# A change to a kernel

A Trainium2 kernel in Tile for eight cores. Each change is traced through the code before it is run; then its result is given, and at the end why.

## The inputs

From the reference program:

~~~python
kernel_name = 'mk_metaformer_d2_conv_nchw256_c907f2'
~~~

The reference program's inputs, by name, type and shape, before any split over the cores:

~~~text
x: bfloat16 [1, 256, 64, 64]
L0_conv_w_qkv: bfloat16 [768, 256]
L0_conv_w_proj: bfloat16 [256, 256]
L0_conv_temperature: bfloat16 [8, 1, 1]
L0_ffn_router_w: bfloat16 [8, 256]
L0_ffn_w1: bfloat16 [8, 256, 256]
L0_ffn_b1: bfloat16 [8, 256]
L0_ffn_w2: bfloat16 [8, 256, 256]
L0_ffn_b2: bfloat16 [8, 256]
L1_conv_theta_w: bfloat16 [128, 256]
L1_conv_theta_b: bfloat16 [128]
L1_conv_phi_w: bfloat16 [128, 256]
L1_conv_phi_b: bfloat16 [128]
L1_conv_g_w: bfloat16 [128, 256]
L1_conv_g_b: bfloat16 [128]
L1_conv_wz_w: bfloat16 [256, 128]
L1_conv_wz_b: bfloat16 [256]
L1_ffn_Wg: bfloat16 [256, 8]
L1_ffn_bg: bfloat16 [8]
L1_ffn_W1: bfloat16 [8, 256, 1024]
L1_ffn_b1: bfloat16 [8, 1024]
L1_ffn_W2: bfloat16 [8, 1024, 256]
L1_ffn_b2: bfloat16 [8, 256]
~~~

## The kernel

This version passes the check below. Parts that the changes do not touch are left out, as marked.

~~~python
import math
import concourse.bass as bass
import concourse.tile as tile
from concourse import mybir
from concourse.kernels.custom_comms.mesh import tile_mesh_allgather_device, tile_mesh_alltoall_device
F32 = mybir.dt.float32
BF = mybir.dt.bfloat16
ACT = mybir.ActivationFunctionType
ALU = mybir.AluOpType
AX = mybir.AxisListType
LOGIT_CAP = 32.0
GROUPS = [list(range(8))]
def input_shard_spec():
    return {"x": (None, None, ("core_a", "core_b", "hbm"), None)}
def kernel(tc, ins, outs):
    nc = tc.nc
    out = outs[0]
    xd = ins["x"][:, :, :, :].rearrange("a (k p) h w -> p (a k) (h w)", p=128)
    from contextlib import ExitStack
    with ExitStack() as es, ExitStack() as pa:
        const = es.enter_context(tc.sbuf_pool(name="const", bufs=1))
        wpool = es.enter_context(tc.sbuf_pool(name="wts", bufs=1))
# ... lines 23 to 30 left out
        xown = kq.tile([128, 2, 512], BF, name="xown")
        nc.sync.dma_start(out=xown[:], in_=xd)
        wq_n = st_.tile([128, 6, 256], BF, name="wq_n")
        wsrc = ins["L0_conv_w_qkv"][:, :].rearrange("(j p) c -> p j c", p=128)
        nc.scalar.dma_start(out=wq_n[:, 0:4], in_=wsrc[:, 0:4])
        temp = const.tile([128, 8], BF, name="temp")
        nc.sync.dma_start(out=temp[:], in_=ins["L0_conv_temperature"][:, :, :].rearrange("h a b -> (a b) h").to_broadcast([128, 8]))
        nc.scalar.dma_start(out=wq_n[:, 4:6], in_=wsrc[:, 4:6])
        wlate = kq.tile([128, 2, 256], BF, name="wlate")
        def nat(name, shape, src):
            t = wpool.tile(shape, BF, name=name)
            nc.sync.dma_start(out=t[:], in_=src)
            return t
# ... lines 44 to 59 left out
        ident = const.tile([128, 128], BF, name="ident")
# ... lines 61 to 63 left out
        qm = [kq.tile([128, 4, 512], BF, name=f"qm{i}") for i in range(2)]
        dummy = st_.tile([128, 512], BF, name="dummy")
        nc.vector.memset(dummy[:], 0.0)
        invn = const.tile([128, 1], BF, name="invn")
        nc.vector.memset(invn[:], 1.0 / 256.0)
        ones_row = const.tile([1, 128], BF, name="ones_row")
        nc.vector.memset(ones_row[:], 1.0)
        blk = const.tile([128, 4], BF, name="blk")
# ... lines 72 to 76 left out
        lnb = const.tile([128, 1], F32, name="lnb")
        nc.vector.memset(lnb[:], 18.0 * math.log(2.0))
        identd = const.tile([128, 2, 2, 64], BF, name="identd")
        identf = const.tile([128, 128], F32, name="identf")
        nc.gpsimd.tensor_copy(out=identf[:], in_=ident[:])
        tmx = const.tile([1, 2], F32, name="tmx")
# ... lines 83 to 86 left out
        big = const.tile([1, 1], mybir.dt.int32, name="big")
        nc.gpsimd.tensor_scalar(out=big[:], in0=tmx[:, 0:1], scalar1=LOGIT_CAP * LOGIT_CAP, scalar2=None, op0=ALU.is_gt)
        x0 = act.tile([128, 4, 256], BF, name="x0")
        projT = wpool.tile([128, 2, 256], BF, name="projT")
        routT = wpool.tile([128, 2, 8], F32, name="routT")
        thT_w = wpool.tile([128, 2, 128], BF, name="thT_w")
        phT_w = wpool.tile([128, 2, 128], BF, name="phT_w")
        gT_w = wpool.tile([128, 2, 128], BF, name="gT_w")
        wzT = wpool.tile([128, 256], BF, name="wzT")
        b1b = wpool.tile([128, 64], F32, name="b1b")
        b1a = wpool.tile([128, 16], F32, name="b1a")
        thbf = wpool.tile([128, 1], F32, name="thbf")
        phbf = wpool.tile([128, 1], F32, name="phbf")
        nc.gpsimd.tensor_copy(out=thbf[:], in_=thb[:])
        nc.gpsimd.tensor_copy(out=phbf[:], in_=phb[:])
        x2 = act.tile([128, 4, 256], F32, name="x2")
        cb0 = act.tile([128, 4, 8], F32, name="cb0")
        cbT0 = act.tile([8, 4, 128], BF, name="cbT0")
        thT0 = act.tile([128, 4, 2, 128], BF, name="thT0")
        aps = pa.enter_context(tc.psum_pool(name="aps", bufs=1))
        mps = pa.enter_context(tc.psum_pool(name="mps", bufs=1))
        sup = ExitStack()
        ups = sup.enter_context(tc.psum_pool(name="ups", bufs=1))
        def al_m(shape, dt):
            return mps.tile(shape, dt, name="m")
        kmine = [kq.tile([128, 256], BF, name=f"kmine{i}") for i in range(4)]
        qsend = [kq.tile([128, 8, 2, 32], BF, name=f"qsend{i}") for i in range(4)]
        vmine = kq.tile([128, 4, 4, 2, 33], BF, name="vmine")
        kall = [kq.tile([128, 8, 256], BF, name=f"kall{i}") for i in range(4)]
        qall = [kq.tile([128, 8, 64], BF, name=f"qall{i}") for i in range(4)]
        vall = [kq.tile([128, 8, 264], BF, name=f"vall{i}") for i in range(4)]
        nc.gpsimd.memset(vmine[:].rearrange("p a t h d -> p (a t h) d")[:, :, 32:33], 1.0)
        xsq = st_.tile([128, 2, 512], BF, name="xsq")
        wsum = kq.tile([128, 6], F32, name="wsum")
        wq_c = st_.tile([128, 6, 256], BF, name="wq_c")
        wTk = kq.tile([128, 2, 256], BF, name="wTk")
        wTv = st_.tile([128, 2, 256], BF, name="wTv")
        wTq = kq.tile([128, 2, 4, 128], BF, name="wTq")
        junk = st_.tile([128, 256], BF, name="junk")
        wslot = {2: "ua", 0: "ub", 4: "ue", 5: "uf", 3: "ue", 1: "ud"}
        def wmean(j, on_act):
            if on_act:
                nc.scalar.activation(out=junk[:], in_=wq_n[:, j], func=ACT.Copy, scale=1.0 / 256.0, accum_out=wsum[:, j:j + 1])
            else:
                nc.vector.tensor_reduce(out=wsum[:, j:j + 1], in_=wlate[:, j // 2] if j in (1, 3) else wq_n[:, j], axis=AX.X, op=ALU.add)
                nc.vector.tensor_scalar(out=wsum[:, j:j + 1], in0=wsum[:, j:j + 1], scalar1=1.0 / 256.0, scalar2=None, op0=ALU.mult)
        def wtrans(j, late=False):
# ... lines 134 to 136 left out
            pt = al_m(sh_, F32) if late else ups.tile(sh_, F32, name=wslot[j])
# ... lines 138 to 146 left out
            (nc.vector.tensor_copy if late else nc.scalar.copy)(out=dst, in_=pt[:])
        def late_qk():
            for j in (3, 1):
                wmean(j, False)
                yield
                yield True
                wtrans(j, True)
                yield True
        def stat_mm(i, sr):
            for tb in range(4):
                for k in range(2):
                    nc.tensor.matmul(out=st[:, i, tb:tb + 1], lhsT=sr[:, k, tb * 128:(tb + 1) * 128], rhs=invn[:],
                                     start=(k == 0), stop=(k == 1))
        mean = st_.tile([128, 2, 4], F32, name="mean")
        m2 = st_.tile([128, 4], F32, name="m2")
        var = st_.tile([128, 4], F32, name="var")
        veps = kq.tile([128, 6, 2, 2], F32, name="veps")
        lnv = st_.tile([128, 4], F32, name="lnv")
        rstd = st_.tile([128, 4], F32, name="rstd")
        def stats():
            nc.vector.tensor_copy(out=mean[:], in_=st[:])
            nc.vector.tensor_tensor(out=m2[:], in0=mean[:, 0], in1=mean[:, 0], op=ALU.mult)
            nc.vector.scalar_tensor_tensor(out=var[:], in0=mean[:, 1], scalar=1e-6, in1=m2[:], op0=ALU.add, op1=ALU.subtract)
            nc.vector.tensor_scalar(out=veps[:, 0:2], in0=var[:].rearrange("p (h t) -> p t h", h=2).unsqueeze(3).to_broadcast([128, 2, 2, 2]),
                                    scalar1=1e-24, scalar2=None, op0=ALU.mult)
            nc.vector.tensor_scalar(out=veps[:, 2:6].rearrange("p t a b -> p t (a b)"), in0=var[:].unsqueeze(2).to_broadcast([128, 4, 4]),
                                    scalar1=1e-24, scalar2=None, op0=ALU.mult)
        def qk_mm(p, i, o):
            if i == 0:
                for hf in range(2):
                    for k in range(2):
                        nc.tensor.matmul(out=o[64 * hf:64 * hf + 64], lhsT=wTk[:, k, 64 * p:64 * p + 64],
                                         rhs=xown[:, k, hf * 256:(hf + 1) * 256], start=(k == 0), stop=(k == 1))
            else:
                for k in range(2):
                    nc.tensor.matmul(out=o, lhsT=wTq[:, k, p], rhs=xown[:, k, (i - 1) * 256:i * 256], start=(k == 0), stop=(k == 1))
        def qk_ss(i, sq, ss):
            for t2 in range(2):
                nc.tensor.matmul(out=ss[:, 2 * i + t2], lhsT=sq[:, i, t2 * 128:(t2 + 1) * 128], rhs=blk[:], start=True, stop=True)
        def qk_floor(ss):
            ssc = prep.tile([128, 6, 4], F32, name="ssc")
            nc.vector.tensor_tensor(out=ssc[:], in0=ss, in1=veps[:].rearrange("p t a b -> p t (a b)"), op=ALU.max)
            return ssc
        def qk_ln(ssc):
            nc.scalar.activation(out=ssc[:], in_=ssc[:], func=ACT.Ln, scale=2.0 ** 36)
        def qk_exp(ssc):
            rn = prep.tile([128, 6, 4], F32, name="rnk")
            nc.scalar.activation(out=rn[:], in_=ssc[:], func=ACT.Exp, scale=-0.5, bias=lnb[:])
            return rn
        def qk_rnx(p, i, rn):
            rnx = prep.tile([128, 2, 4, 32], BF, name=f"rnx{i}")
            if i == 1:
                tq = temp[:, 2 * p:2 * p + 2].unsqueeze(1).to_broadcast([128, 8, 2])
                nc.vector.tensor_tensor(out=rn[:, 2:6].rearrange("p t (a h) -> p (t a) h", a=2),
                                        in0=rn[:, 2:6].rearrange("p t (a h) -> p (t a) h", a=2), in1=tq, op=ALU.mult)
            nc.vector.tensor_copy(out=rnx[:], in_=rn[:, 2 * i:2 * i + 2].unsqueeze(3).to_broadcast([128, 2, 4, 32]))
            return rnx
        def qk_bc(p, i, rnx, raw, o):
            for t2 in range(2):
                nc.tensor.matmul(out=o[:, t2 * 128:(t2 + 1) * 128], lhsT=rnx[:, t2].rearrange("p h d -> p (h d)"), rhs=ident[:], start=True, stop=True)
            if i == 0:
                nc.vector.tensor_tensor(out=kmine[p][:], in0=o, in1=raw[:, 0], op=ALU.mult)
            else:
                nc.vector.tensor_tensor(out=qsend[p][:, :, :, 16 * (i - 1):16 * i].rearrange("p r j g -> p g r j"),
                                        in0=o.rearrange("p (g r j) -> p g r j", r=8, j=2),
                                        in1=raw[:, i].rearrange("p (g r j) -> p g r j", r=8, j=2), op=ALU.mult)
        def ksend(p):
            tile_mesh_allgather_device(tc, kall[p][:], kmine[p][:], "R p f -> S p R f", replica_groups=GROUPS, stream=f"k{p}")
        def qsend_(p):
            tile_mesh_alltoall_device(tc, qall[p][:], qsend[p][:].rearrange("p r j g -> p r (j g)"), replica_groups=GROUPS, stream=f"q{p}")
        def vsend(p):
            tile_mesh_allgather_device(tc, vall[p][:], vmine[:, p].rearrange("p t h d -> p (t h d)"), "R p f -> S p R f",
                                       replica_groups=GROUPS, stream=f"v{p}")
        def qmask(p):
            for rg in range(4):
                nc.vector.tensor_copy(out=qm[p % 2][32 * rg:32 * rg + 32, rg].rearrange("p (j s g) -> p j s g", j=2, s=8),
                                      in_=qall[p][32 * rg:32 * rg + 32].rearrange("p s (j g) -> p j s g", j=2))
        def qk_gen(p):
            sq = prep.tile([128, 3, 256], BF, name="ksq")
            raw = prep.tile([128, 3, 256], BF, name="kraw")
            for i in range(3):
                o = al_m([128, 256], F32)
                qk_mm(p, i, o[:])
                nc.vector.tensor_copy(out=raw[:, i], in_=o[:])
                nc.vector.tensor_tensor(out=sq[:, i], in0=raw[:, i], in1=raw[:, i], op=ALU.mult)
                yield i < 2
            yield True
            ss = al_m([128, 6, 4], F32)
            for i in range(3):
                qk_ss(i, sq, ss)
            ssc = qk_floor(ss[:])
            yield
            yield
            qk_ln(ssc)
            yield
            rn = qk_exp(ssc)
            yield
            rx = [qk_rnx(p, i, rn) for i in range(3)]
            yield
            yield True
            for i in range(3):
                o = al_m([128, 256], F32)
                qk_bc(p, i, rx[i], raw, o[:])
                if i == 0:
                    ksend(p)
                yield i < 2
            qsend_(p)
            vsend(p)
        def tr(dst, srcs, n=128):
            pt = al_m([128, len(srcs), n], BF)
            for i, s_ in enumerate(srcs):
                nc.tensor.transpose(out=pt[:, i], in_=s_, identity=ident[:n, :n])
            nc.vector.tensor_copy(out=dst, in_=pt[:])
        def late_weights():
            for j in range(2):
                tr(projT[:, :, j * 128:(j + 1) * 128], [wp_n[:, j, k * 128:(k + 1) * 128] for k in range(2)])
                yield True
            tr(routT[:], [rt_n[:, k * 128:(k + 1) * 128] for k in range(2)], n=8)
            yield True
            tr(b1a[:].unsqueeze(1), [b1a_n[:]], n=16)
            yield True
            for p in range(4):
                pt = al_m([128, 2, 128], BF)
                for j in range(2):
                    for k in range(2):
                        nc.tensor.transpose(out=pt[64 * j:64 * j + 64, k], in_=xown[:, k, j * 256 + p * 64:j * 256 + p * 64 + 64],
                                            identity=ident[:])
                nc.vector.tensor_copy(out=x0[:, p].rearrange("p (k c) -> p k c", k=2), in_=pt[:])
                yield True
            for d, s_ in ((thT_w, th_n), (phT_w, ph_n), (gT_w, g_n)):
                tr(d[:], [s_[:, k * 128:(k + 1) * 128] for k in range(2)])
                yield True
            tr(wzT[:].rearrange("p (j c) -> p j c", j=2), [wz_n[:, j] for j in range(2)])
            yield True
            tr(b1b[:].unsqueeze(1), [b1b_n[:]], n=64)
        with tc.manual_schedule(engines={mybir.EngineType.PE, mybir.EngineType.Activation, mybir.EngineType.DVE}):
            nc.scalar.preload_act_table_set("natural_log_exp_and_others")
            dm = ups.tile([128, 512], F32, name="ud")
# ... lines 285 to 295 left out
            sq0 = prep.tile([128, 3, 256], BF, name="ksq")
            raw0 = prep.tile([128, 3, 256], BF, name="kraw")
            ss0 = al_m([128, 6, 4], F32)
            kr = ups.tile([128, 256], F32, name="uc")
            qr = ups.tile([128, 2, 256], F32, name="ud")
# ... lines 301 to 320 left out
            kb = ups.tile([128, 256], F32, name="ua")
            qk_bc(0, 0, rx0[0], raw0, kb[:])
            ksend(0)
            qb_ = ups.tile([128, 2, 256], F32, name="ub")
# ... lines 325 to 335 left out
            for t2 in range(2):
                vp = (ups if t2 else aps).tile([128, 2, 256], F32, name="uc" if t2 else "av")
# ... lines 338 to 340 left out
                        nc.tensor.matmul(out=vp[:, i], lhsT=xown[:, k, tb * 128:(tb + 1) * 128], rhs=wTv[:, k],
                                         start=(k == 0), stop=(k == 1))
                for i in range(2):
                    tb = t2 * 2 + i
                    nc.scalar.activation(out=vmine[:, :, tb, :, 0:32], in_=vp[:, i].rearrange("p (a h d) -> p a h d", a=4, h=2),
                                         func=ACT.Copy, scale=rstd[:, tb:tb + 1])
            vsend(0)
        sup.close()
        sps = pa.enter_context(tc.psum_pool(name="sps", bufs=3))
        w1a = wpool.tile([128, 8, 2, 256], BF, name="w1a")
        w2a = wpool.tile([128, 8, 2, 256], BF, name="w2a")
        w1b = wpool.tile([128, 8, 2, 1024], BF, name="w1b")
        w2b = wpool.tile([128, 8, 8, 256], BF, name="w2b")
        for w in (w1a, w2a, w1b, w2b):
            nc.gpsimd.tensor_copy(out=w[0:1, :, 0, 0], in_=vall[0][0:1, :, 0])
        nc.gpsimd.tensor_copy(out=wlate[0:1, :, 0:4], in_=vall[0][0:1, 0:2, 0:4])
        nc.sync.dma_start(out=wlate[:], in_=wsrc[:, 1:4:2])
        nc.sync.dma_start(out=w1a[:], in_=ins["L0_ffn_w1"][:, :, :].rearrange("e (k p) h -> p e k h", p=128))
        nc.sync.dma_start(out=w2a[:], in_=ins["L0_ffn_w2"][:, :, :].rearrange("e (k p) h -> p e k h", p=128))
        w1s = ins["L1_ffn_W1"][:, :, :].rearrange("e (k p) h -> p e k h", p=128)
        w2s = ins["L1_ffn_W2"][:, :, :].rearrange("e (k p) h -> p e k h", p=128)
        for e in range(8):
            nc.sync.dma_start(out=w1b[:, e], in_=w1s[:, e])
            nc.sync.dma_start(out=w2b[:, e], in_=w2s[:, e])
        sst.close()
        hc = es.enter_context(tc.sbuf_pool(name="hc", bufs=1))
        cbB = [hc.tile([128, 8, 128], BF, name=f"cbB{p}") for p in range(3)]
        hpre = [hc.tile([128, 16, 128], BF, name=f"hpre{p}") for p in range(3)]
        attn = [act.tile([128, 4, 64], BF, name=f"attn{p}") for p in range(4)]
        def gating(lg, cb, full, tanh):
            n = lg.shape[1]
            lgs = bp.tile([128, n, 8], F32, name="lgs")
            nc.vector.tensor_copy(out=lgs[:], in_=lg)
            m8 = bp.tile([128, n, 8], F32, name="m8")
            for tb in range(n):
                nc.vector.max(out=m8[:, tb], in_=lgs[:, tb])
            d = bp.tile([128, n, 8], F32, name="d_")
            if tanh:
                hm = bp.tile([128, n, 1], F32, name="hm")
                nc.vector.tensor_tensor(out=hm[:], in0=m8[:, :, 0:1], in1=m8[:, :, 1:2], op=ALU.add)
                nc.vector.scalar_tensor_tensor(out=d[:], in0=hm[:].to_broadcast([128, n, 8]), scalar=-0.5, in1=lgs[:], op0=ALU.mult, op1=ALU.add)
            else:
                nc.vector.tensor_tensor(out=d[:], in0=lgs[:], in1=m8[:, :, 0:1].to_broadcast([128, n, 8]), op=ALU.subtract)
            mk = bp.tile([128, n, 8], F32, name="mk")
            nc.vector.tensor_tensor(out=mk[:], in0=lgs[:], in1=m8[:, :, 1:2].to_broadcast([128, n, 8]), op=ALU.is_ge)
            yield
            yield
            ex = bp.tile([128, n, 8], F32, name="ex")
            nc.scalar.activation(out=ex[:], in_=d[:], func=ACT.Tanh if tanh else ACT.Exp)
            yield
            if tanh:
                nc.vector.tensor_scalar(out=ex[:], in0=ex[:], scalar1=0.5, scalar2=0.5, op0=ALU.mult, op1=ALU.add)
                if not full:
                    nc.vector.tensor_tensor(out=cb, in0=mk[:], in1=ex[:], op=ALU.mult)
                    return
            nc.vector.tensor_tensor(out=mk[:], in0=mk[:], in1=ex[:], op=ALU.mult)
            sm = bp.tile([128, n], F32, name="sm")
            nc.vector.tensor_reduce(out=sm[:], in_=mk[:], axis=AX.X, op=ALU.add)
            if tanh:
                nc.vector.tensor_scalar(out=sm[:], in0=sm[:], scalar1=1e-12, scalar2=None, op0=ALU.max)
            else:
                z = bp.tile([128, n], F32, name="z")
                nc.vector.tensor_reduce(out=z[:], in_=ex[:], axis=AX.X, op=ALU.add)
                nc.vector.scalar_tensor_tensor(out=sm[:], in0=z[:], scalar=1e-12, in1=sm[:], op0=ALU.mult, op1=ALU.max)
            rs = bp.tile([128, n, 1], F32, name="rs")
            nc.vector.reciprocal(out=rs[:, :, 0], in_=sm[:])
            nc.vector.tensor_tensor(out=cb, in0=mk[:], in1=rs[:].to_broadcast([128, n, 8]), op=ALU.mult)
        def ln_stats(src, mv):
            bst = bp.tile([128, 6], F32, name="bnst")
            nc.vector.bn_stats(out=bst[:], in_=src)
            nc.vector.bn_aggr(out=mv, in_=bst[:])
        def ln_rstd(rstd_, mv, eps):
            ve = bp.tile([128, 4, 1], F32, name="lnve")
            n = rstd_.shape[1]
            nc.vector.tensor_scalar(out=ve[:, 0:n], in0=mv[:, :, 1:2], scalar1=eps, scalar2=None, op0=ALU.add)
            yield
            yield
            nc.scalar.activation(out=ve[:, 0:n], in_=ve[:, 0:n], func=ACT.Ln)
            yield
            nc.scalar.activation(out=rstd_, in_=ve[:, 0:n], func=ACT.Exp, scale=-0.5)
            yield
        def run_to(g_, n):
            for _ in range(n):
                next(g_)
        def run(g_):
            for _ in g_:
                pass
        def block_front(p, al):
            pr = al([128, 256], F32)
            for j in range(2):
                for kk in range(2):
                    nc.tensor.matmul(out=pr[64 * j:64 * j + 64], lhsT=attn[p][:, 2 * j + kk], rhs=projT[:, kk], start=(kk == 0), stop=(kk == 1))
            x1 = bp.tile([128, 256], F32, name="x1")
            nc.vector.tensor_tensor(out=x1[:], in0=pr[:], in1=x0[:, p], op=ALU.add)
            mv = bp.tile([128, 1, 2], F32, name="mv")
            ln_stats(x1[:], mv[:, 0])
            rs_ = bp.tile([128, 1, 1], F32, name="lnr")
            yield from ln_rstd(rs_[:], mv[:], 1e-5)
            th = bp.tile([128, 256], F32, name="th")
            nc.vector.tensor_scalar(out=th[:], in0=x1[:], scalar1=mv[:, 0, 0:1], scalar2=rs_[:, 0], op0=ALU.subtract, op1=ALU.mult)
            nc.gpsimd.tensor_tensor(out=x2[:, p], in0=x1[:], in1=th[:], op=ALU.add)
            yield True
            tp = al([128, 2, 128], F32)
            t32 = bp.tile([128, 2, 128], F32, name="t32")
            for k in range(2):
                nc.tensor.transpose(out=tp[:, k], in_=th[:, k * 128:(k + 1) * 128], identity=identf[:])
                if k == 0:
                    yield True
            nc.vector.tensor_copy(out=thT0[:, p], in_=tp[:])
            nc.vector.tensor_copy(out=t32[:], in_=tp[:])
            yield
            yield True
            lg = al([128, 1, 8], F32)
            for k in range(2):
                nc.tensor.matmul(out=lg[:, 0], lhsT=t32[:, k], rhs=routT[:, k], start=(k == 0), stop=(k == 1))
            yield from gating(lg[:], cb0[:, p:p + 1], True, p == 3)
            yield
        def block_h(p, al, direct):
            for g in range(4 if direct else 8):
                n = 4 if direct else 2
                hp_ = al([128, n, 128], F32)
                for i in range(n):
                    em = n * g + i
                    e, m = em // 2, em % 2
                    for k in range(2):
                        nc.tensor.matmul(out=hp_[:, i], lhsT=w1a[:, e, k, m * 128:(m + 1) * 128], rhs=thT0[:, p, k], start=(k == 0), stop=(k == 1))
                nc.vector.tensor_tensor(out=hpre[p][:, n * g:n * g + n], in0=hp_[:],
                                        in1=b1a[:, n * g:n * g + n].unsqueeze(2).to_broadcast([128, n, 128]), op=ALU.add)
                yield True
        def block_cb(p, al):
            cbx = bp.tile([128, 8, 128], BF, name="cbx")
            nc.vector.tensor_copy(out=cbx[:], in_=cb0[:, p].unsqueeze(2).to_broadcast([128, 8, 128]))
            yield True
            for q in range(4):
                cp = al([128, 2, 128], F32)
                for i in range(2):
                    nc.tensor.matmul(out=cp[:, i], lhsT=cbx[:, 2 * q + i], rhs=ident[:], start=True, stop=True)
                nc.vector.tensor_copy(out=cbB[p][:, 2 * q:2 * q + 2], in_=cp[:])
                yield True
            ct = al([8, 128], F32)
            nc.tensor.transpose(out=ct[:], in_=cb0[:, p], identity=identf[:])
            nc.vector.tensor_copy(out=cbT0[:, p], in_=ct[:])
            yield True
        def block_in_attention(p):
            yield from block_front(p, al_m)
            queue.append(block_h(p, al_m, False))
            queue.append(block_cb(p, al_m))
        def block_y(p, al, act_done):
            hv = hpre[p][:].rearrange("p (e m) t -> p e m t", m=2)
            if not act_done:
                nc.scalar.activation(out=hpre[p][:], in_=hpre[p][:], func=ACT.Gelu)
            yield
            for m in range(2):
                nc.vector.tensor_tensor(out=hv[:, :, m], in0=hv[:, :, m], in1=cbB[p][:], op=ALU.mult)
            y = al([128, 256], F32)
            nc.tensor.matmul(out=y[:], lhsT=cbT0[:, p], rhs=b2a[:], start=True, stop=False)
            for em in range(16):
                nc.tensor.matmul(out=y[:], lhsT=hpre[p][:, em], rhs=w2a[:, em // 2, em % 2], start=False, stop=(em == 15))
            nc.vector.tensor_tensor(out=x2[:, p], in0=y[:], in1=x2[:, p], op=ALU.add)
        units = [(p, r, t2, hf, hh) for p in range(4) for r in range(8) for t2 in range(2) for hf in range(2) for hh in range(2)]
        batches = [units[u:u + 2] for u in range(0, len(units), 2)]
        avs = {}
        queue = [qk_gen(1), late_qk(), late_weights(), qk_gen(2), qk_gen(3)]
        uses_pe = {}
        def emit_s(b):
            us = batches[b]
            s = sps.tile([128, 2, 512], F32, name="s")
            for x_, (p, r, t2, hf, hh) in enumerate(us):
                rg = 64 * hf + 32 * hh
                if r + t2 + rg == 0:
                    qmask(p)
                nc.tensor.matmul(out=s[:, x_], lhsT=kall[p][:, r, t2 * 128:(t2 + 1) * 128], rhs=qm[p % 2][:, rg // 32], start=True, stop=True)
            pt = pp.tile([128, 2, 512], BF, name="p")
            nc.scalar.activation(out=pt[:, 0:len(us)], in_=s[:, 0:len(us)], func=ACT.Exp)
            return pt
        def emit_av(b, pt):
            for x_, (p, r, t2, hf, hh) in enumerate(batches[b]):
                first = r + t2 + hf + hh == 0
                if first:
                    avs[0] = aps.tile([128, 2, 4, 33], F32, name="av")
                av = avs[0]
                last = r == 7 and t2 + hf == 2
                vv = vall[p][:, r].rearrange("p (t h d) -> p t h d", t=4, h=2)[:, hf * 2 + t2, hh]
                for qb in range(4):
                    nc.tensor.matmul(out=av[:, hh, qb], lhsT=pt[:, x_, qb * 128:(qb + 1) * 128], rhs=vv,
                                     start=(first and qb == 0), stop=last, skip_group_check=True)
                if last and hh == 1:
                    rc = bp.tile([128, 2, 4], F32, name="rc")
                    nc.vector.reciprocal(out=rc[:], in_=av[:, :, :, 32])
                    for h2 in range(2):
                        nc.vector.tensor_tensor(out=attn[p][:, :, h2 * 32:(h2 + 1) * 32], in0=av[:, h2, :, 0:32],
                                                in1=rc[:, h2].unsqueeze(2).to_broadcast([128, 4, 32]), op=ALU.mult)
                    if p < 3:
                        queue.append(block_in_attention(p))
        with tc.manual_schedule(engines={mybir.EngineType.PE, mybir.EngineType.Activation}):
            ptiles = {b: emit_s(b) for b in range(3)}
            for b in range(len(batches)):
                if b + 3 < len(batches):
                    ptiles[b + 3] = emit_s(b + 3)
                emit_av(b, ptiles.pop(b))
                busy = False
                for g_ in queue[0:2]:
                    pe = uses_pe.get(g_, True)
                    if pe and busy:
                        continue
                    busy |= pe
                    r_ = next(g_, "end")
                    if r_ == "end":
                        queue.remove(g_)
                    uses_pe[g_] = bool(r_)
            while queue:
                run(queue.pop(0))
        def guarded_attention():
            for p in range(4):
                qmask(p)
                qp = qm[p % 2]
                av = aps.tile([128, 2, 4, 33], F32, name="av")
                for hh in range(2):
                    nmb = bp.tile([128, 4], BF, name="g_nmb")
                    for qb in range(4):
                        mx = bp.tile([128, 8], F32, name="g_mx")
                        for hf in range(2):
                            for r in range(0, 8, 4):
                                s = sps.tile([128, 2, 512], F32, name="s")
                                for i in range(2):
                                    nc.tensor.matmul(out=s[:, i], lhsT=qp[:, 2 * hf + hh, qb * 128:(qb + 1) * 128],
                                                     rhs=kall[p][:, r + 2 * i:r + 2 * i + 2].rearrange("p r t -> p (r t)"), start=True, stop=True)
                                c = 2 * hf + r // 4
                                nc.vector.tensor_reduce(out=mx[:, c:c + 1], in_=s[:].rearrange("p a b -> p (a b)"), axis=AX.X, op=ALU.max)
                        nc.vector.tensor_reduce(out=nmb[:, qb:qb + 1], in_=mx[:, 0:4], axis=AX.X, op=ALU.max, negate=True)
                    nrow = bp.tile([1, 512], BF, name="g_nrow")
                    np_ = al_m([1, 512], F32)
                    for qb in range(4):
                        nc.tensor.matmul(out=np_[:, qb * 128:(qb + 1) * 128], lhsT=nmb[:, qb:qb + 1], rhs=ident[:], start=True, stop=True)
                    nc.vector.tensor_copy(out=nrow[:], in_=np_[:])
                    for u in range(32):
                        r, t2, hf = u // 4, (u // 2) % 2, u % 2
                        if hf == 0:
                            s = sps.tile([128, 2, 512], F32, name="s")
                            pt = pp.tile([128, 2, 512], BF, name="p")
                        nc.tensor.matmul(out=s[:, hf], lhsT=kall[p][:, r, t2 * 128:(t2 + 1) * 128], rhs=qp[:, 2 * hf + hh], start=True, stop=False)
                        nc.tensor.matmul(out=s[:, hf], lhsT=ones_row[:], rhs=nrow[:], start=False, stop=True)
                        if hf == 0:
                            continue
                        nc.scalar.activation(out=pt[:], in_=s[:], func=ACT.Exp)
                        vv = vall[p][:, r].rearrange("p (t h d) -> p t h d", t=4, h=2)
                        for hf in range(2):
                            for qb in range(4):
                                nc.tensor.matmul(out=av[:, hh, qb], lhsT=pt[:, hf, qb * 128:(qb + 1) * 128], rhs=vv[:, hf * 2 + t2, hh],
                                                 start=(hh == 0 and u == 1 and hf == 0 and qb == 0), stop=(u == 31 and hf == 1), skip_group_check=True)
                rc = bp.tile([128, 2, 4], F32, name="rc")
                nc.vector.reciprocal(out=rc[:], in_=av[:, :, :, 32])
                for h2 in range(2):
                    nc.vector.tensor_tensor(out=attn[p][:, :, h2 * 32:(h2 + 1) * 32], in0=av[:, h2, :, 0:32],
                                            in1=rc[:, h2].unsqueeze(2).to_broadcast([128, 4, 32]), op=ALU.mult)
                if p < 3:
                    for g_ in (block_front(p, al_m), block_h(p, al_m, False), block_cb(p, al_m)):
                        run(g_)
        need_max = nc.values_load(big[0:1, 0:1], min_val=0, max_val=1)
        with tc.If(need_max > 0):
            guarded_attention()
        pa.close()
        with ExitStack() as pb:
            ps = pb.enter_context(tc.psum_pool(name="ps", bufs=4))
            hp = pb.enter_context(tc.psum_pool(name="hp", bufs=4))
            hbs = ExitStack()
            hb = hbs.enter_context(tc.sbuf_pool(name="hb", bufs=2, side="right"))
            the_p = hbs.enter_context(tc.sbuf_pool(name="the_p", bufs=3, side="right"))
            cvs = ExitStack()
            cv = cvs.enter_context(tc.sbuf_pool(name="cv", bufs=1, side="right"))
            t1 = pb.enter_context(tc.sbuf_pool(name="t1", bufs=1))
            cbB.append(cv.tile([128, 8, 128], BF, name="cbB3"))
            hpre.append(cv.tile([128, 16, 128], BF, name="hpre3"))
            def al_p(shape, dt):
                return ps.tile(shape, dt, name="ps")
            def al_h(shape, dt):
                return hp.tile(shape, dt, name="h")
            def to_ch(dst, src, dt, idn, pool, also=None):
                for k in range(2):
                    pt = pool([128, 4, 2, 64], dt)
                    for p in range(4):
                        nc.tensor.transpose(out=pt[:, p].rearrange("p j i -> p (j i)"), in_=src[:, p, k * 128:(k + 1) * 128], identity=idn)
                    for i, d in enumerate([dst] if also is None else [dst, also]):
                        dv = d[:, k].rearrange("p (j b i) -> p j b i", j=2, b=4)
                        (nc.vector.tensor_copy if i == 0 else nc.scalar.copy)(out=dv, in_=pt[:].rearrange("p b j i -> p j b i"))
            mhalf = t1.tile([128, 1], F32, name="mhalf")
            nc.gpsimd.memset(mhalf[:], -0.5)
            iota = t1.tile([128, 1024], mybir.dt.float16, name="iota")
            tri = t1.tile([128, 128], BF, name="tri")
            ones_sq = t1.tile([128, 128], BF, name="ones_sq")
            iota_i = cv.tile([128, 1024], mybir.dt.int32, name="iota_i")
# ... lines 632 to 634 left out
            wgf = t1.tile([128, 2, 8], F32, name="wgf")
            nc.gpsimd.tensor_copy(out=wgf[:], in_=wg[:])
            wgc = t1.tile([128, 2, 8], F32, name="wgc")
            nc.gpsimd.affine_select(out=tri[:], in_=ones_sq[:], compare_op=ALU.is_gt, fill=0.0, base=0, pattern=[[1, 128]], channel_multiplier=-1)
            with tc.manual_schedule(engines={mybir.EngineType.Activation, mybir.EngineType.PE, mybir.EngineType.DVE}):
                for p in range(3):
                    nc.scalar.activation(out=hpre[p][:], in_=hpre[p][:], func=ACT.Gelu)
                def hmul(p, m):
                    hv = hpre[p][:].rearrange("p (e m) t -> p e m t", m=2)
                    nc.vector.tensor_tensor(out=hv[:, :, m], in0=hv[:, :, m], in1=cbB[p][:], op=ALU.mult)
                mv4 = t1.tile([128, 4, 2], F32, name="mv4")
                def y_mm(p):
                    y = ps.tile([128, 256], F32, name="ps")
                    nc.tensor.matmul(out=y[:], lhsT=cbT0[:, p], rhs=b2a[:], start=True, stop=False)
                    for m in range(2):
                        for e in range(8):
                            nc.tensor.matmul(out=y[:], lhsT=hpre[p][:, 2 * e + m], rhs=w2a[:, e, m], start=False, stop=(m == 1 and e == 7))
                    return y
                def y_add(p, y):
                    nc.vector.tensor_tensor(out=x2[:, p], in0=y[:], in1=x2[:, p], op=ALU.add)
                    ln_stats(x2[:, p], mv4[:, p])
                def h3(g):
                    hp_ = al_h([128, 4, 128], F32)
                    for i in range(4):
                        em = 4 * g + i
                        for k in range(2):
                            nc.tensor.matmul(out=hp_[:, i], lhsT=w1a[:, em // 2, k, (em % 2) * 128:(em % 2 + 1) * 128], rhs=thT0[:, 3, k],
                                             start=(k == 0), stop=(k == 1))
                    for i in range(4):
                        nc.scalar.activation(out=hpre[3][:, 4 * g + i], in_=hp_[:, i], func=ACT.Gelu, bias=b1a[:, 4 * g + i:4 * g + i + 1])
# ... lines 665 to 671 left out
                x1 = bp.tile([128, 256], F32, name="x1")
                nc.vector.tensor_tensor(out=x1[:], in0=pr[:], in1=x0[:, 3], op=ALU.add)
                mv = bp.tile([128, 1, 2], F32, name="mv")
                ln_stats(x1[:], mv[:, 0])
                ve = bp.tile([128, 1], F32, name="ve3")
                nc.vector.tensor_scalar(out=ve[:], in0=mv[:, 0, 1:2], scalar1=1e-5, scalar2=None, op0=ALU.add)
                rs_ = bp.tile([128, 1], F32, name="rs3")
# ... lines 679 to 681 left out
                th3 = bp.tile([128, 256], F32, name="th")
# ... lines 683 to 685 left out
                t32 = bp.tile([128, 2, 128], F32, name="t32")
# ... lines 687 to 703 left out
                cbx = bp.tile([128, 8, 128], BF, name="cbx")
# ... lines 705 to 720 left out
                rs4 = t1.tile([128, 4, 1], F32, name="rs4")
                xhb = cv.tile([128, 4, 256], BF, name="xhb")
                xhT = cv.tile([128, 2, 512], BF, name="xhT")
                px = t1.tile([128, 2, 2, 2, 64], BF, name="px")
                xp = t1.tile([128, 2, 2, 2, 32], BF, name="xp")
                def xh(h):
                    run(ln_rstd(rs4[:, 2 * h:2 * h + 2], mv4[:, 2 * h:2 * h + 2], 1e-6))
                    for p in (2 * h, 2 * h + 1):
                        nc.vector.tensor_scalar(out=xhb[:, p], in0=x2[:, p], scalar1=mv4[:, p, 0:1], scalar2=rs4[:, p], op0=ALU.subtract, op1=ALU.mult)
                def pool_half(h):
                    for k in range(2):
                        pt = al_p([128, 2, 2, 64], BF)
                        for i in range(2):
                            nc.tensor.transpose(out=pt[:, i].rearrange("p j i -> p (j i)"), in_=xhb[:, 2 * h + i, k * 128:(k + 1) * 128], identity=ident[:])
                        (nc.scalar.copy if k else nc.vector.tensor_copy)(
                            out=xhT[:, k].rearrange("p (j b i) -> p j b i", j=2, b=4)[:, :, 2 * h:2 * h + 2], in_=pt[:].rearrange("p b j i -> p j b i"))
                    xv = xhT[:].rearrange("p k (j b w two) -> p k j b w two", j=2, b=2, two=2)
                    for j in range(2):
                        nc.vector.tensor_tensor(out=px[:, :, j, h], in0=xv[:, :, j, h, :, 0], in1=xv[:, :, j, h, :, 1], op=ALU.max)
                    nc.vector.tensor_tensor(out=xp[:, :, :, h], in0=px[:, :, :, h, 0:32], in1=px[:, :, :, h, 32:64], op=ALU.max)
# ... lines 741 to 746 left out
                mine = t1.tile([128, 256], BF, name="mine")
                xpf = xp[:].rearrange("p k j h w -> p k (j h w)")
                pph = [ps.tile([128, 128], F32, name="ps") for _ in range(2)]
# ... lines 750 to 755 left out
                every = cv.tile([128, 8, 128], BF, name="every")
                gall = cv.tile([128, 8, 128], BF, name="gall")
                tile_mesh_allgather_device(tc, every[:], mine[:, 0:128], "R p f -> S p R f", replica_groups=GROUPS, stream="ph")
                tsend = t1.tile([128, 8, 64], BF, name="tsend")
                tp = ps.tile([128, 512], F32, name="ps")
# ... lines 761 to 764 left out
                tq = t1.tile([128, 8, 64], BF, name="tq")
# ... lines 766 to 769 left out
                x4 = t1.tile([128, 4, 256], F32, name="x4")
                rsp = t1.tile([128, 4, 2], F32, name="rsp")
# ... lines 772 to 776 left out
                cm = ps.tile([128, 8], F32, name="ps")
# ... lines 778 to 781 left out
                def hi_lo(name, src, shape):
                    t = t1.tile([128, 2] + shape, BF, name=name)
                    nc.vector.tensor_copy(out=t[:, 0], in_=src)
                    nc.vector.tensor_tensor(out=t[:, 1], in0=src, in1=t[:, 0], op=ALU.subtract)
                    return t
                wgx = hi_lo("wgx", wgc[:], [2, 8])
                cw = ps.tile([128, 8], F32, name="ps")
# ... lines 789 to 792 left out
                g1 = cv.tile([128, 8, 129], BF, name="g1")
                nc.gpsimd.memset(g1[:, :, 128:129], 1.0)
                nc.gpsimd.tensor_copy(out=g1[:, :, 0:128], in_=gall[:])
                x4T = t1.tile([128, 4, 2, 128], F32, name="x4T")
                lga = t1.tile([128, 4, 8], F32, name="lga")
                def x4_t(p):
                    pt = ps.tile([128, 2, 128], F32, name="ps")
                    for k in range(2):
                        nc.tensor.transpose(out=pt[:, k], in_=x4[:, p, k * 128:(k + 1) * 128], identity=identf[:])
                    nc.scalar.copy(out=x4T[:, p], in_=pt[:])
                def logit(p):
                    lg = ps.tile([128, 8], F32, name="ps")
                    for k in range(2):
                        nc.tensor.matmul(out=lg[:], lhsT=x4T[:, p, k], rhs=wgc[:, k], start=(k == 0), stop=(k == 1))
                    nc.scalar.copy(out=lga[:, p], in_=lg[:])
                nmx = t1.tile([128, 4, 3], F32, name="nmx")
                m2t = t1.tile([128, 4, 128], BF, name="m2t")
                prow, pTs = {}, {}
                def scores(tb):
                    prow[tb] = cv.tile([128, 8, 128], BF, name=f"prow{tb % 2}")
                    sm = []
                    for i in range(2):
                        sm.append(hp.tile([128, 512], F32, name="h"))
                        for r in range(4):
                            nc.tensor.matmul(out=sm[i][:, r * 128:(r + 1) * 128], lhsT=tqv[:, tb], rhs=every[:, i * 4 + r], start=True, stop=True)
                        nc.vector.tensor_reduce(out=nmx[:, tb, i:i + 1], in_=sm[i][:], axis=AX.X, op=ALU.max, negate=True)
                    nc.vector.tensor_tensor(out=nmx[:, tb, 2:3], in0=nmx[:, tb, 0:1], in1=nmx[:, tb, 1:2], op=ALU.min)
                    for i in range(2):
                        nc.scalar.activation(out=prow[tb][:, 4 * i:4 * i + 4], in_=sm[i][:].rearrange("p (r t) -> p r t", r=4), func=ACT.Exp,
                                             bias=nmx[:, tb, 2:3])
                def turn(tb):
                    pTs[tb] = cv.tile([128, 8, 128], BF, name=f"pT{tb % 2}")
                    for i in range(2):
                        pt = ps.tile([128, 4, 128], BF, name="ps")
                        for r in range(4):
                            nc.tensor.transpose(out=pt[:, r], in_=prow[tb][:, 4 * i + r], identity=ident[:])
                        (nc.vector.tensor_copy if i else nc.scalar.copy)(out=pTs[tb][:, 4 * i:4 * i + 4], in_=pt[:])
                def weigh(tb):
                    a2 = ps.tile([128, 129], F32, name="ps")
                    for r in range(8):
                        nc.tensor.matmul(out=a2[:], lhsT=pTs[tb][:, r], rhs=g1[:, r], start=(r == 0), stop=(r == 7))
                    rc2 = small.tile([128, 1], F32, name="rc2")
                    nc.vector.reciprocal(out=rc2[:], in_=a2[:, 128:129])
                    nc.vector.tensor_scalar(out=m2t[:, tb], in0=a2[:, 0:128], scalar1=rc2[:], scalar2=None, op0=ALU.mult)
# ... lines 837 to 858 left out
            thS = f2.tile([128, 2, 1536], BF, name="thS")
            yS = f2.tile([128, 2, 1536], BF, name="yS")
            nc.gpsimd.memset(thS[:, :, 1024:1536], 0.0)
            sel = f2.tile([128, 4, 1024], BF, name="sel")
            cbT = t1.tile([8, 512], BF, name="cbT")
            wselT = f2.tile([128, 8, 512], BF, name="wselT")
            yR = hpre[0][:].rearrange("p (b k) c -> p b k c", k=2)
            x5T = [t1.tile([128, 2, 256], BF, name=f"x5T{i}") for i in range(2)]
            cb = t1.tile([128, 4, 8], F32, name="cb")
            sc = t1.tile([128, 4, 16], F32, name="sc")
            nc.gpsimd.memset(sc[:], 0.0)
            mv5 = t1.tile([128, 4, 2], F32, name="mv5")
            rs5 = t1.tile([128, 4, 1], F32, name="rs5")
            lgs = t1.tile([128, 4, 8], F32, name="lgs1")
            m8 = t1.tile([128, 4, 8], F32, name="m81")
            mkb = t1.tile([128, 4, 8], BF, name="mkb")
            PE_, ACT_, DVE_ = mybir.EngineType.PE, mybir.EngineType.Activation, mybir.EngineType.DVE
            with tc.manual_schedule(engines={PE_, ACT_, DVE_}):
                bst5 = t1.tile([128, 4, 6], F32, name="bst5")
                pz = [ps.tile([128, 256], F32, name="ps") for _ in range(4)]
                lgb = hp.tile([128, 4, 8], F32, name="h")
# ... lines 880 to 895 left out
                nmr = t1.tile([128, 4, 1], F32, name="nmr")
# ... lines 897 to 904 left out
                rk = ps.tile([128, 5, 8], F32, name="ps")
# ... lines 906 to 911 left out
                wu = hp.tile([128, 512], F32, name="h")
                for i in range(11):
                    nc.tensor.matmul(out=wu[:], lhsT=ident[:], rhs=w2b[:, 0, 0:2].rearrange("p a c -> p (a c)"), start=True, stop=True)
                hm = t1.tile([128, 4, 1], F32, name="hm1")
                nc.vector.tensor_tensor(out=hm[:], in0=m8[:, :, 0:1], in1=m8[:, :, 1:2], op=ALU.add)
                dd = t1.tile([128, 4, 8], F32, name="dd1")
# ... lines 918 to 922 left out
                pos = t1.tile([128, 4, 8], F32, name="pos")
# ... lines 924 to 926 left out
                p8 = t1.tile([128, 4, 8], F32, name="p8")
                for p in range(4):
                    nc.vector.max(out=p8[:, p], in_=pos[:, p])
                cnt = t1.tile([1, 16], mybir.dt.int32, name="cnt")
# ... lines 931 to 934 left out
                def load_co(e, engines):
                    return nc.values_load(cnt[0:1, e:e + 1], engines=engines, min_val=1, max_val=512, skip_runtime_bounds_check_because=why)
                def load_of(e):
                    of[e] = nc.values_load(cnt[0:1, 8 + e:9 + e], engines=[DVE_], min_val=0, max_val=1024, skip_runtime_bounds_check_because=why)
# ... lines 939 to 941 left out
                gp = [ps.tile([128, 512], F32, name="ps") for _ in range(4)]
                for p in range(4):
                    s1, s2 = [the_p.tile([128, 1024], BF, name="the") if p == 1 else hb.tile([128, 1024], BF, name=f"wa{i}") for i in range(2)]
# ... lines 945 to 957 left out
                w12 = t1.tile([128, 4, 2], F32, name="w12")
                def weights():
                    nc.vector.tensor_scalar(out=dd[:], in0=dd[:], scalar1=0.5, scalar2=0.5, op0=ALU.mult, op1=ALU.add)
                    nc.vector.tensor_tensor(out=cb[:], in0=dd[:], in1=mkb[:], op=ALU.mult)
                    eq = t1.tile([128, 4, 8], F32, name="eq")
                    nc.vector.tensor_tensor(out=eq[:], in0=pos[:], in1=p8[:, :, 0:1].to_broadcast([128, 4, 8]), op=ALU.is_equal)
                    nc.vector.tensor_tensor(out=eq[:], in0=eq[:], in1=cb[:], op=ALU.mult)
                    nc.vector.tensor_reduce(out=w12[:, :, 0], in_=eq[:], axis=AX.X, op=ALU.add)
                    nc.vector.tensor_scalar(out=w12[:, :, 1], in0=w12[:, :, 0], scalar1=-1.0, scalar2=1.0, op0=ALU.mult, op1=ALU.add)
                def wsel(p):
                    a = [hb.tile([128, 1024], BF, name=f"wa{i}") for i in range(2)]
                    for i in range(2):
                        nc.vector.tensor_scalar(out=a[i][:], in0=iota[:], scalar1=p8[:, p, i:i + 1], scalar2=w12[:, p, i:i + 1],
                                                op0=ALU.is_equal, op1=ALU.mult)
                    nc.gpsimd.tensor_tensor(out=sel[:, p], in0=a[0][:], in1=a[1][:], op=ALU.add)
                def wsel_t(b):
                    pt = ps.tile([128, 4, 2, 64], BF, name="ps")
                    for p in range(4):
                        nc.tensor.transpose(out=pt[:, p].rearrange("p j i -> p (j i)"), in_=sel[:, p, b * 128:(b + 1) * 128], identity=ident[:])
                    nc.vector.tensor_copy(out=wselT[:, b].rearrange("p (j b i) -> p j b i", j=2, b=4), in_=pt[:].rearrange("p b j i -> p j b i"))
                def cb_t():
                    pt = ps.tile([8, 4, 2, 64], F32, name="ps")
                    for p in range(4):
                        nc.tensor.transpose(out=pt[:, p].rearrange("p j i -> p (j i)"), in_=cb[:, p], identity=identf[:])
                    nc.vector.tensor_copy(out=cbT[:].rearrange("p (j b i) -> p j b i", j=2, b=4), in_=pt[:].rearrange("p b j i -> p j b i"))
# ... lines 983 to 985 left out
                def fetch(e):
                    if e == 0:
                        the[0] = thS[:, :, 0:512]
                        return
                    load_of(e)
                    the[e] = the_p.tile([128, 2, 512], BF, name="the")
                    nc.vector.tensor_copy(out=the[e][:], in_=thS[:, :, bass.ds(of[e], 512)])
                def shapes(e):
                    rp, ra, rv = [q_.shape_register(8 + e) for q_ in (nc.tensor, nc.scalar, nc.vector)]
                    nc.tensor.move_shape([rp], [[(1, cp_[e])]])
                    nc.scalar.move_shape([ra], [[(1, co[e])]])
                    nc.vector.move_shape([rv], [[(1, load_co(e, [DVE_]))]])
                    return rp, ra, rv
                regs = {}
                def up(e, m):
                    if m == 0:
                        regs[e] = shapes(e)
                        hT[e] = hb.tile([128, 8, 512], BF, name="hT")
                    rp, ra, _ = regs[e]
                    h = hp.tile([128, 512], F32, name="h")
                    for k in range(2):
                        nc.tensor.matmul(out=h[:].shape_from_register(rp), lhsT=w1b[:, e, k, m * 128:(m + 1) * 128],
                                         rhs=the[e][:, k].shape_from_register(rp), start=(k == 0), stop=(k == 1))
                    nc.scalar.activation(out=hT[e][:, m].shape_from_register(ra), in_=h[:].shape_from_register(ra), func=ACT.Gelu,
                                         bias=b1b[:, e * 8 + m:e * 8 + m + 1])
                def down(e, k):
                    rp, _, rv = regs[e]
                    y = ps.tile([128, 512], F32, name="ps")
                    for m in range(8):
                        nc.tensor.matmul(out=y[:].shape_from_register(rp), lhsT=w2b[:, e, m, k * 128:(k + 1) * 128],
                                         rhs=hT[e][:, m].shape_from_register(rp), start=(m == 0), stop=(m == 7))
                        if m % 2:
                            yield
                    nc.vector.tensor_copy(out=yst[e % 2][:, k].shape_from_register(rv), in_=y[:].shape_from_register(rv))
                    if k == 1:
                        nc.vector.tensor_copy(out=yS[:, :, bass.ds(of[e], 512)] if e else yS[:, :, 0:512], in_=yst[e % 2])
                def y_t(q):
                    for i in range(2):
                        pt = ps.tile([128, 2, 2, 128], BF, name="ps")
                        c = 4 * q + 2 * i
                        for b in range(2):
                            for k in range(2):
                                nc.tensor.transpose(out=pt[:, b, k], in_=yS[:, k, (c + b) * 128:(c + b + 1) * 128], identity=ident[:])
                        (nc.scalar.copy if i else nc.vector.tensor_copy)(out=yR[:, c:c + 2], in_=pt[:])
                acc = []
                def combine(t2, q):
                    if q == 0:
                        acc.append(hp.tile([128, 2, 256], F32, name="h"))
# ... lines 1034 to 1081 left out
            for t2 in range(2):
                fin = fp_.tile([128, 8, 512], BF, name=f"fin{t2}")
# ... lines 1084 to 1090 left out
~~~

## The check

Each version is built for the chip and then run in the instruction-level simulator with its race detector on. The run must end, and the outputs must be finite and agree with the reference within bounds. A version can fail by a data race, a semaphore race, a deadlock, NaN or inf, wrong values, a read of memory that it has not written, or a refusal by the build. The simulator fills memory that was never written with NaN and refuses most reads of bytes that still belong to an earlier tile. Tile gives a tile its slot at its first write; tiles of one tag take their slots in the order in which the code first writes them, while other ready work may be reordered; a deadlock over slots is found when the kernel is built. The race detector takes semaphore waits and drains, with what follows from them, as order. Queue order serves between TensorE's matmuls and transposes, except in the row-tile case below; on another engine it does not order a compute instruction's write after an earlier compute instruction's read, whatever the distance. It also counts as data races, when nothing orders them, two engines on one PSUM bank and 32-partition quadrant, reads included; two matmuls from different row tiles of one tiling mode into one bank and quadrant; and two Pool instructions in which different Q7 cores both read or both write the same 16 partitions, the cores being counted from each operand's start partition. A wait on an engine's compute instruction covers its earlier compute instructions. Most reads of SBUF or PSUM bytes last written under another tensor's name are refused, padding included.

## Change 1, to the kernel above

~~~diff
--- before.py
+++ after.py
@@ -444,8 +444,6 @@
             t32 = bp.tile([128, 2, 128], F32, name="t32")
             for k in range(2):
                 nc.tensor.transpose(out=tp[:, k], in_=th[:, k * 128:(k + 1) * 128], identity=identf[:])
-                if k == 0:
-                    yield True
             nc.vector.tensor_copy(out=thT0[:, p], in_=tp[:])
             nc.vector.tensor_copy(out=t32[:], in_=tp[:])
             yield
@@ -500,7 +498,11 @@
         units = [(p, r, t2, hf, hh) for p in range(4) for r in range(8) for t2 in range(2) for hf in range(2) for hh in range(2)]
         batches = [units[u:u + 2] for u in range(0, len(units), 2)]
         avs = {}
-        queue = [qk_gen(1), late_qk(), late_weights(), qk_gen(2), qk_gen(3)]
+        def in_turn(*gens):
+            for g_ in gens:
+                yield from g_
+                yield True
+        queue = [in_turn(qk_gen(1), late_qk(), qk_gen(2), qk_gen(3)), late_weights()]
         uses_pe = {}
         def emit_s(b):
             us = batches[b]
~~~

### Trace

1. Hunk by hunk.
 - Hunk 1 drops `if k == 0: yield True` in `block_front`. It touches the step boundary between the two transposes into `tp`, a tile of PSUM tag "m" (`mps`, bufs=1).
 - Hunk 2 adds generator `in_turn` and changes `queue` from five entries to two: `in_turn(qk_gen(1), late_qk(), qk_gen(2), qk_gen(3))` and `late_weights()`. It changes the emission order on PE and Activation. No shape, pool or tag changes.

2. Does hunk 1 keep `tp` whole? `tp = al([128, 2, 128], F32)` is 1 KiB per partition, inside one bank. Both transposes are now emitted together, followed by the copies to `thT0` and `t32`. No other generator can take the single "m" slot between k=0 and k=1, so one chance of a slot cycle goes away. The following `yield` then `yield True` still announces the router matmul as PE work.

3. Does any other generator hold an "m" tile across a yield?
 - `qk_gen`: each `o` is written and copied before its yield; `ss` is consumed by `qk_floor` in the same step.
 - `late_weights`: `tr` copies `pt` at once, and the `x0` loop copies before yielding.
 - `block_front`: `pr` is read into `x1`, and `lg` into `lgs`, before the next yield.
 - `block_h` and `block_cb` drain each tile in its step.
 - `wtrans` is partly left out, but it is called within one step and its shown last line copies `pt`.
 Every "m" tile's reader is therefore emitted before the next "m" tile, and the PE order cannot cycle on that slot.

4. Are the K and Q sends emitted before their readers? Entry 0 advances on every iteration, since `busy` starts False. `qk_gen` takes 14 calls, and its last call also emits `in_turn`'s `yield True`. `late_qk` takes 7.
 - `qk_gen(1)`: b=0..13, with `ksend` at b=10 and `qsend_`, `vsend` at b=13.
 - `late_qk`: b=14..20.
 - `qk_gen(2)`: b=21..34.
 - `qk_gen(3)`: b=35..48; the wrapper ends at b=49.
 Each p has 64 units, so 32 batches. `emit_s(b + 3)` first touches p=1 at b=29, p=2 at b=61, p=3 at b=93. All sends precede these, by 16, 27 and 45 iterations.

5. Is `late_qk` still ahead of its consumers? j=3 and j=1 read `wlate`, whose DMA is emitted before the loop. The destination lines in `wtrans` are left out. Whatever their slices, `late_qk` preceded `qk_gen(2)` and still does. `qk_gen(1)` is now emitted wholly before `late_qk`. Could it need those transposes? It reads `wTk` columns 64..127 and `wTq[:, k, 1]`, within the first 128 output channels, which fit j=2 and j=0, handled before the loop. Nothing printed makes p=1 depend on j=3 or j=1.

6. Does `late_weights` finish before `block_front(0)`? It always announces PE, so it runs only when entry 0 does not. Free calls of `qk_gen` are 4, 6..10 and 14; of `late_qk`, 2 and 5. Slots: b=3, 5, 6, 7, 8, 9, 13, 15, 18, 24, 26, 27, 28. That is 13, exactly its 12 yields and the closing call. `projT`, `routT`, `x0` and `b1a` are written by b=28. `block_in_attention(0)` is appended in `emit_av(31)`; b=31 is call 11 of `qk_gen(2)`, a PE step, so it starts at b=34.

7. Later queue: `block_front(0)` runs b=34..38, then its transposes at b=40, router at b=42, and the end at b=46. `block_h(0)` starts at b=48, `in_turn` is removed at b=49, `block_h` ends at b=57, and `block_cb(0)` takes b=58..64. The loop iterates the copy `queue[0:2]`, so removal is safe. `block_in_attention(1)` is appended at b=63 and starts at b=65, so two fronts do not share `bp` tags at once.

8. Prep tags "ksq", "kraw", "ssc", "rnk": the pool depth is left out. The three `qk_gen` now run strictly one after another, so at most one set is open, and demand on slots can only shrink. Collectives are still issued in the order p=1, 2, 3 on streams of their own.

9. PSUM engine conflicts: the Trainium skill's PSUM page makes two engines in one bank and quadrant an error, and Tile serialises such pairs within a tensor; successive "m" tiles are separated by the slot release. DVE reads `tp` only after both transposes.

10. Weighing: no fault was found. The riskiest new access is `block_front(0)` reading `projT` and `x0` with `late_weights` now beside `in_turn`; the count to b=28 against b=34 closes it. The forecast is a pass, with small doubt from `wtrans` and the undisplayed pool depths.

Verdict before the run: it passes the check (chance of passing: 93 in 100).

### Result

The version passed the check.

## Why change 1 passed

A near version deadlocked:

~~~text
concourse.bass_interp.DeadlockException: Deadlock detected!
Tile m_1268 (needed by I-1269, InstMatmult from kernel.py::182) is waiting for a slot of tag 'm' (without tag= or offset=, a tile's tag is its name) of pool 'mps' (bufs=1); all of that tag's slots are held by m_1252.
If the tiles on a line above must be live at the same time, raise bufs= for their tag or give some of them another tag.
Core 0, ins I-1270, InstMatmult from kernel.py::182 deadlocked waiting for instruction I-1269, InstMatmult from kernel.py::182 to start in instruction I-1270
[cut]
~~~

From that version to this one:

~~~diff
--- before.py
+++ after.py
@@ -445,6 +445,4 @@
             for k in range(2):
                 nc.tensor.transpose(out=tp[:, k], in_=th[:, k * 128:(k + 1) * 128], identity=identf[:])
-                if k == 0:
-                    yield True
             nc.vector.tensor_copy(out=thT0[:, p], in_=tp[:])
             nc.vector.tensor_copy(out=t32[:], in_=tp[:])
@@ -504,5 +502,6 @@
             for g_ in gens:
                 yield from g_
-        queue = [qk_gen(1), late_weights(), in_turn(late_qk(), qk_gen(2), qk_gen(3))]
+                yield True
+        queue = [in_turn(qk_gen(1), late_qk(), qk_gen(2), qk_gen(3)), late_weights()]
         uses_pe = {}
         def emit_s(b):
~~~

It could most easily have broken at the single slot of tag `m` (`mps`, `bufs=1`). The rule is code plus message: a tile whose later PE use is emitted after another `m` tile's first PE use makes the PE order cyclic.

The near version yielded between the two transposes into `tp` and had no `yield True` between generators. Traced by hand, `qk_gen(2)` then ends its step with `yield i < 2`, False, yet the following call at b=39 runs on into `qk_gen(3)`'s first matmuls. `block_front(0)` therefore also runs at b=39 and emits only the k=0 transpose. At b=40 the PE step emits `qk_mm(3, 1, ...)`, whose `m` tile precedes the k=1 transpose. That fits the message: a waiting `InstMatmult` from line 182, which by the printed line markers is the `wTq[:, k, p]` matmul, and a held `m_1252`, which must be `tp`, the only printed `m` tile left open across a yield.

Here both transposes and both copies are emitted in one step, so no `m` tile is held across a yield in the printed lines. `yield True` also makes the resumption announce PE. By the trace's count, b=40 and b=41 are both free of PE steps in the new queue order, so there the split would likely have passed as well. Added alone to the near version, with its queue order, `yield True` would not cure it: by hand count the k=0 transpose would fall at b=40, beside the last call of `qk_gen(2)`, and `qk_gen(3)` would open an `m` tile at b=41 before the k=1 transpose (neither was run).

In the kernel before the change, `qk_gen(2)` and `qk_gen(3)` were separate entries, and both had ended before `block_front(0)` reached its transposes. The deadlock gives no program for a chip.

The trace in hindsight. Steps 2 and 3 decided it: the split's removal takes away the slot cycle, and every printed `m` tile is drained within its step. The recount agrees: `late_weights` ends at b=28, `block_front(0)` starts at b=34, and sends precede use by 16, 27 and 45 iterations. Step 4 used the added `yield True` in its counts but did not say that without it a step announced as free would run PE work. Steps 3 and 5 rested partly on the left-out body of `wtrans`, and step 8 on an unprinted `prep` depth. The pass settles those doubts for this build and simulator only.

To carry over. When generators that share a one-slot PSUM tag are chained or reordered, check that none yields between two PE writes to one tile, and that each step's yielded flag describes the whole next call, including a run-on into the next generator.
